# A change to a kernel

A Trainium2 kernel in raw Bass. Each change is traced through the code before it is run; then its result is given, and at the end why.

## The inputs

From the reference program:

~~~python
kernel_name = 'mk_vit_tower_d1_tok_img512_r4_1c4fde'
~~~

The reference program's inputs, by name, type and shape:

~~~text
x: float32 [8, 512, 64, 2]
L0_tok_w1: float32 [64, 8]
L0_tok_w2: float32 [64, 8]
L0_tok_w3: float32 [64, 64]
L0_tok_w4: float32 [64, 8]
L0_tok_w5: float32 [64, 8]
L0_tok_w6: float32 [64, 64]
L0_tok_w7: float32 [64, 8]
L0_tok_w8: float32 [64, 8]
L0_tok_w9: float32 [64, 64]
L0_tok_w10: float32 [64, 8]
L0_tok_w11: float32 [64, 8]
L0_tok_w12: float32 [64, 64]
L0_tok_alpha: float32 [1]
L0_tok_gamma: float32 [1]
L0_attn_norm_g: float32 [128]
L0_attn_norm_b: float32 [128]
L0_attn_W_in: float32 [256, 128]
L0_attn_W_res: float32 [256, 256]
L0_attn_A: float32 [256]
L0_attn_W_B: float32 [256, 128]
L0_attn_w_delta: float32 [128]
L0_attn_b_delta: float32 []
L0_attn_ro_g: float32 [256]
L0_attn_ro_b: float32 [256]
L0_attn_W_ro: float32 [128, 256]
L0_attn_b_ro: float32 [128]
L0_attn_W_gate: float32 [128, 128]
L0_attn_b_gate: float32 [128]
L0_ffn_Wa: float32 [3, 160, 160]
L0_ffn_ba: float32 [3, 160]
L0_ffn_Ws: float32 [3, 160, 160]
L0_ffn_bs: float32 [3, 160]
~~~

## The kernel

This version passes the check below. Parts that the changes do not touch are left out, as marked.

~~~python
from contextlib import ExitStack
import numpy as np
import concourse.bass as bass
from concourse import mybir
F32 = mybir.dt.float32
F16 = mybir.dt.float16
BF16 = mybir.dt.bfloat16
I32 = mybir.dt.int32
ALU = mybir.AluOpType
ACT = mybir.ActivationFunctionType
AX_X = mybir.AxisListType.X
B, L, C = 8, 512, 64
D = C // 8
P = 128
NA = 4
NQ = L // P
NT = NQ * B
H = 256
NH = H // P
# ... lines 20 to 22 left out
AHEAD = 9
ROW = P // NA
STACK = 3
PV = C + 2
# ... lines 27 to 31 left out
MATS = COLS_AT + 3 * NH + 3
# ... lines 33 to 41 left out
def build(nc, x, w_wall, w_mats, w_rows, out):
    ctx = ExitStack()
    with ctx:
        def sb(name, shape, dt=F32):
            return ctx.enter_context(nc.sbuf_tensor(name, shape, dt))
        def sem(name):
            return ctx.enter_context(nc.semaphore(name))
# ... lines 49 to 53 left out
        mats = sb("mats", [P, MATS])
        res_raw = mats[:, 0:NH * H]
        in_raw = mats[:, 512:768]
        b_raw = mats[:, 768:1024]
        ro_raw = mats[:, 1024:1280].rearrange("p (m k) -> p m k", m=NH)
        gate_t = mats[:, GATE_AT:GATE_AT + P + 1]
        a_cols, ro_g_cols, ro_b_cols = (mats[:, COLS_AT + n * NH:COLS_AT + n * NH + NH] for n in range(3))
        cols = mats[:, COLS_AT + 3 * NH:COLS_AT + 3 * NH + 3]
# ... lines 62 to 73 left out
        b_t = sb("b_t", [P, H])
# ... lines 75 to 83 left out
        SSM_LEN = NH * (NQ + 1) * B * P
        keep = sb("keep", [P, SSM_LEN + 2 * P])
        values = keep[:, 0:B * NQ * NA * VW // 2].bitcast(F16).rearrange("p (n a w) -> p n a w", a=NA, w=VW)
        q_stack = keep[:, B * NQ * NA * VW // 2:B * NQ * NA * VW // 2 + B * L // 2].bitcast(F16).rearrange("p (b l) -> p b l", b=B)
# ... lines 88 to 118 left out
        x_hat = sb("x_hat", [P, P])
        x_hat_t = sb("x_hat_t", [P, P])
        gate_pre = sb("gate_pre", [P, P])
        h_all = sb("h_all", [P, NT, P])
        gate_all = sb("gate_all", [P, NT, P])
# ... lines 124 to 131 stand in the diff
        kp_hi = kp[:, :].bitcast(BF16).rearrange("p (m b two) -> p m b two", m=NH, two=2)[:, :, :, 1]
        kp_lo = sb("kp_lo", [P, NH * B], F16)
        carry_id = sb("carry_id", [P, P], F16)
        carry_id_top = sb("carry_id_top", [P, P], BF16)
        keep_row = sb("keep_row", [P, P])
        delta = sb("delta", [P, NT])
        sp_tmp = sb("sp_tmp", [P, 3, NT])
# ... lines 139 to 146 left out
        ssm = keep[:, 0:SSM_LEN].rearrange("p (m q n) -> p m q n", m=NH, q=NQ + 1)
# ... lines 148 to 152 left out
        PS = ctx.enter_context(nc.psum_tensor("PS", [P, 8, 512], F32))
        PRE = [PS[:, i, :].rearrange("p (r m t b) -> p r m t b", r=REGIONS, m=NH, b=B) for i in range(2)]
        X = [PS[:, 2 + a, :] for a in range(NA)]
        TURNED16 = X[0].bitcast(F16)[:, 0:P]
        OUT = PS[:, 6, 0:NA * PV].rearrange("p (a w) -> p a w", a=NA)
# ... lines 158 to 163 stand in the diff
        x_loaded = [sem(f"x_loaded_{b}") for b in range(B)]
        const_ready = sem("const_ready")
        ballast_ready = sem("ballast_ready")
        bounds_turned = sem("bounds_turned")
        bounds_spread = sem("bounds_spread")
# ... lines 169 to 178 left out
        b_t_ready = sem("b_t_ready")
# ... lines 180 to 215 left out
        xn_ready = sem("xn_ready")
        gated = sem("gated")
        gate_raw = sem("gate_raw")
# ... lines 219 to 226 left out
        sigma_ready = sem("sigma_ready")
        sigma_half = sem("sigma_half")
        sp_step = sem("sp_step")
        sp_ready = sem("sp_ready")
        k_cols_free = sem("k_cols_free")
# ... lines 232 to 238 stand in the diff
        r_mean_ready = sem("r_mean_ready")
        r_squared = sem("r_squared")
        r_var_ready = sem("r_var_ready")
        r_dev_ready = sem("r_dev_ready")
        readout_scaled = sem("readout_scaled")
# ... lines 244 to 262 left out
        FREE, TWO_FREE, FOUR_FREE, EIGHT_FREE, ROWS_FREE = 1, 2, 4, 8, NH * B
# ... lines 264 to 267 left out
        def tiles_at(work, p, newest):
            for lag in range(3):
                j = newest - lag
                if 0 <= j < NT:
                    work(p + STEPS * lag, j)
        def of_a(p, first, step):
            a = (p - first) // step
            return a if 0 <= a < NA and p == first + a * step else None
# ... lines 276 to 279 left out
        def over_border(j):
            return j >= AHEAD and (j - AHEAD) % REGIONS == REGIONS - 1
        def half_q(c):
            return c // 2
        FIRST_DECAY = NT - AHEAD + 1
        FIRST_READ = FIRST_DECAY + 1
        LAGS = 5
        IN_SCAN = (BODIES - FIRST_READ) * 4
        FULL = NT - B
        SPLIT = NT - B + B // 2
# ... lines 290 to 295 stand in the diff
        def gate_of(j):
            return gate_all[:, j, :] if j < FULL else gate_last[:, j - FULL, :]
        sums_last = [one[:, FULL:NT, :] for one in (h_all, gate_all)]
        def last_quarter(j):
            pair, late = (j - FULL) % (B // 2), (j - FULL) // (B // 2)
            return pair * 2 * P + late * P
        def fed_for(j):
            return (j // 4 if j < FULL else 2 * (NQ - 1) + (j - FULL) // 2 if j < SPLIT else 2 * NQ - 1) * 8 + 8
        def body_readouts(readout, t, i):
            n = (i - FIRST_READ) * 4 + t // 4
            active = range(LAGS) if not isinstance(i, int) else range(min(LAGS, n + 1))
            readout(t % 4, n, (t // 4) % 2, active)
        def rest_of_readouts(readout):
            for n in range(IN_SCAN, NT + LAGS - 1):
                for u in range(4):
                    readout(u, n, n % 2, range(max(0, n - NT + 1), LAGS), alone=True)
# ... lines 312 to 317 left out
        block = ctx.enter_context(nc.Block())
        @block.sync
        def _(sp):
            sp.dma_start(wall[:, :], w_wall).then_inc(wall_loaded, 16)
            for b in range(B):
# ... lines 323 to 328 stand in the diff
                    sp.dma_start(h_last[rows_to, half * B // 2:half * B // 2 + B // 2, :],
                                 h_all[rows_from, FULL + side:NT:2, :]).then_inc(halves_moved, 16)
            sp.wait_ge(gate_scaled, NT)
            for half in range(2):
                for side in range(2):
                    rows_to, rows_from = (slice(n * HALF, n * HALF + HALF) for n in (side, half))
                    sp.dma_start(gate_last[rows_to, half * B // 2:half * B // 2 + B // 2, :],
                                 gate_all[rows_from, FULL + side:NT:2, :]).then_inc(halves_moved, 16)
            for j in range(0, FULL):
                sp.wait_ge(r_out, j + 1)
                sp.dma_start(out_v[:, tile_q(j):tile_q(j) + 1, j % B:j % B + 1, :], gate_all[:, j:j + 1, :]).then_inc(out_done, 16)
            for j in range(FULL, NT):
                sp.wait_ge(r_out, j + 1)
                pair = (j - FULL) % (B // 2)
                first = L - P + (j - FULL) // (B // 2) * HALF
                for side in range(2):
                    sp.dma_start(out[2 * pair + side, first:first + HALF, :], gate_last[side * HALF:side * HALF + HALF, j - FULL, :]
                                 ).then_inc(out_done, 16)
            sp.wait_ge(out_done, 16 * (NT + B))
        @block.gpsimd
        def _(pool):
            g = nc.gpsimd
            for one in start_free:
                pool.sem_inc(one, FREE)
            for two in start_two_free:
                pool.sem_inc(two, TWO_FREE)
            for eight in (read_piece, ssm_done):
                pool.sem_inc(eight, EIGHT_FREE)
# ... lines 357 to 371 left out
            g.memset(xn[:, :, 0:1], 0.0)
# ... lines 373 to 377 left out
            def root(first, last, n):
                pool.wait_ge(sc_step, n)
                g.tensor_tensor(s_two[:, first:last], s_col[:, first:last], minus_half[:, :].to_broadcast([P, last - first]), ALU.pow
# ... lines 381 to 390 left out
            def gate_scale(j):
                pool.wait_ge(norm_ready, j + 1)
                if j > 1:
                    pool.wait_ge(gate_raw, j - 1)
# ... lines 395 to 397 left out
            def work(p, j):
                i = j + p // STEPS - AHEAD
# ... lines 400 to 405 left out
            def mixes():
                pool.wait_ge(mix_made, 1)
                pool.wait_ge(scaled, 2)
                for b in range(B):
                    last = g.tensor_scalar(mix_s[:, b, :], mix[:, :], inv_s[:, b:b + 1], None, ALU.mult)
                last.then_inc(mix_ready, 1)
# ... lines 412 to 419 left out
            for j in range(AHEAD - 1):
# ... lines 421 to 424 left out
            for i in range(FIRST_DECAY):
                for p in range(STEPS):
                    tiles_at(work, p, i + AHEAD)
            def readout(u, n, e, active, alone=False):
                def blend_ends(j):
# ... lines 430 to 437 left out
                    g.tensor_tensor(now, r_base, r_diff, ALU.add).then_inc(h2_ready, 1)
                if 3 in active and u == 0 and n <= IN_SCAN:
                    blend_ends(n - 3)
                if 1 in active and u == 2:
                    j = n - 1
                    pool.wait_ge(r_squared, 2 * j + 2)
                    g.tensor_tensor(r_var[:, :], r_ss[:, 1 - e, :], r_eps[:, :], ALU.add).then_inc(r_var_ready, 1)
# ... lines 445 to 448 left out
                if 3 in active and u == 2:
# ... lines 450 to 454 left out
                    g.tensor_tensor(ln_small[:, s, 0:1], ln_mv[:, s, 1:2], eps_col[:, :], ALU.add).then_inc(ln_var_ready, 1)
# ... lines 456 to 462 left out
                if 2 in active and u == 3 and not alone:
# ... lines 464 to 470 left out
                    g.tensor_tensor(r_base, r_act[:, e, 1, :], now, ALU.add).then_inc(r_base_ready, 1)
            pool.wait_ge(h_ready, NT)
            pool.wait_ge(gate_scaled, NT)
# ... lines 474 to 481 left out
        def _(act):
            a_ = nc.scalar
            act.dma_start(mats[:, :], w_mats).then_inc(mats_loaded, 16)
            act.dma_start(rows[:, :], w_rows.to_broadcast([P, ROWS])).then_inc(rows_loaded, 16)
            act.preload_act_table(ACT.Exp)
            def square(b):
                act.wait_ge(x_loaded[b], 16)
                a_.activation(h_all[:, b * NQ:b * NQ + NQ, :].rearrange("p n c -> p (n c)"), x_t[:, b, :], ACT.Square, accum_out=energy[:, b:b + 1]).then_inc(squared, 1)
            def evacuate(b, k):
# ... lines 491 to 493 left out
                if k < 2:
                    if b > 0:
                        act.wait_ge(stacked, n - 3)
                    a_.activation(rounded[:, k, :], PS[:, n % 2, :], ACT.Identity, scale=sign_s[:, k, b:b + 1],
                                  bias=k_bias[:, b:b + 1] if k else 0.0).then_inc(rounded_ready, 1)
                else:
                    if n == 2:
                        act.wait_ge(const_ready, 3)
                    v1 = values[:, b * NQ + 2 * (k - 2):b * NQ + 2 * (k - 2) + 2, :, 0:C].rearrange("p n a c -> p (n a) c")
                    a_.activation(v1, PS[:, n % 2, :].rearrange("p (a c) -> p a c", c=C), ACT.Identity, scale=s_col[:, b:b + 1]
# ... lines 504 to 508 left out
            def weights_of(j, a):
# ... lines 510 to 513 left out
                a_.activation(prob[:, a, :], X[a], ACT.Exp, scale=e_of[j % B])
            def high_part(j, a):
                if j > 0:
                    act.wait_ge(pv_done, (j - 1) * NA + a + 1)
                a_.activation(prob_hi[:, a, :], X[a], ACT.Exp, scale=e_of[j % B]).then_inc(prob_ready, 1)
            def heads(j):
                act.wait_ge(coef_ready, j + 1)
                for k in range(2):
                    last = a_.activation(o_mul[:, k, :], OUT[:, 2 * k, 0:C], ACT.Copy, scale=coef[:, 2 * k:2 * k + 1])
                last.then_inc(o_ready, 1)
            def hat_taken(j):
# ... lines 525 to 528 left out
                a_.activation(x_hat_t[:, :], MISC[:, 0:P], ACT.Copy).then_inc(hat_copied, 1)
                a_.activation(xn[:, b, 1 + q * P:1 + q * P + P], MISC[:, 0:P], ACT.Identity, scale=cols[:, 0:1], bias=cols[:, 1:2]
                              ).then_inc(xn_ready, 1)
            def gate_tanh(j):
                act.wait_ge(gate_raw, j + 1)
                a_.activation(gate_all[:, j, :], gate_pre[:, :], ACT.Tanh, scale=0.5).then_inc(gate_ready, 1)
            def gate_half(j):
                act.wait_ge(gate_ready, j + 1)
                a_.activation(gate_all[:, j, :], gate_all[:, j, :], ACT.Identity, scale=0.5, bias=half_col[:, :]).then_inc(gate_scaled, 1)
            def work(p, j):
                a = of_a(p, 8, 2)
                if a is not None:
                    weights_of(j, a)
                a = of_a(p, 9, 2)
                if a is not None:
# ... lines 544 to 546 left out
                if p == (30 if j == NT - 1 else hat_slot(33, j)) and j >= AHEAD - 1:
                    gate_tanh(j)
                if p == (31 if j == NT - 1 else hat_slot(36, j)) and j >= AHEAD - 1:
                    gate_half(j)
            def scan(t, i, r):
                act.wait_ge(pre_ready, i * STEPS + (t + 1))
                pre = PRE[t % 2][:, r, :, t // 2, :]
                a_.activation(y16[:, :].rearrange("p (m b) -> p m b", m=NH), pre, ACT.Tanh, scale=back).then_inc(y16_ready, 1)
                a_.activation(ys[:, :, bass.ds(i * STEPS + (1 + t), 1)].rearrange("p (m b) o -> p m (b o)", m=NH), pre,
                              ACT.Tanh, scale=back).then_inc(acted, 1)
                a_.activation(kp[:, :].rearrange("p (m b) -> p m b", m=NH), pre, ACT.Copy, scale=keep_scale
# ... lines 558 to 567 left out
            for j in range(AHEAD - 1):
# ... lines 569 to 594 left out
            for p in range(8, STEPS):
                work(p, AHEAD - 1)
                if p == 13:
                    gate_tanh(AHEAD - 2)
            act.wait_ge(wt_ready, 2)
            back = act.alloc_register("back")
# ... lines 601 to 611 stand in the diff
                    tiles_at(work, t, i + AHEAD)
            def decay(n):
                c, m = n // 2, n % 2
                act.wait_ge(spread, 4 * c + 4)
                a_.activation(ssm[:, m, 1 + c // 2, (c % 2) * 4 * P:(c % 2) * 4 * P + 4 * P], PS[:, 2 + c % 4, :], ACT.Exp,
                              scale=a_cols[:, m:m + 1]).then_inc(decayed, 1)
            def readout(u, n, e, active, alone=False):
                def norm(j, s):
# ... lines 620 to 622 left out
                    a_.activation(gate_of(j),
                                  h_of(j), ACT.Identity,
                                  scale=ln_small[:, s, 0:1], bias=ln_small[:, s, 2:3]).then_inc(r_out, 1)
                def gelu(j):
                    act.wait_ge(readout_scaled, j + 1 + TWO_FREE)
                    act.wait_ge(h2_ready, j - 1 + TWO_FREE)
                    a_.activation(r_act[:, e, :, :], r_pre[:, e, :, :], ACT.Gelu).then_inc(r_gelu, 1)
                def mean_of(j, r, e):
                    act.wait_ge(read_piece, j * 4 + 2 * r + 2 + EIGHT_FREE)
                    a_.activation(r_mean[:, e, r:r + 1], PS[:, read_banks(j, e) + r, 3 * P:3 * P + 1], ACT.Copy).then_inc(r_mean_ready, 1)
                def spread_of(j, r, e):
# ... lines 634 to 636 left out
                    pairs = PS[:, read_banks(j, e) + r, 0:NH * P].rearrange("p (m n) -> p m n", m=NH)
                    a_.activation(r_sq, pairs, ACT.Square, bias=r_mean[:, e, r:r + 1], accum_out=r_ss[:, e, r:r + 1]
# ... lines 639 to 647 left out
                    mean_of(n, 0, e)
                if 4 in active and u == 3:
                    norm(n - 4, e)
            act.wait_ge(sp_step, 4)
            a_.activation(sp_tmp[:, 0, FULL:NT], sp_tmp[:, 0, FULL:NT], ACT.Exp, scale=-1.0).then_inc(sp_ready, 1)
# ... lines 653 to 658 stand in the diff
            for i in range(FIRST_READ, BODIES):
                for t in range(STEPS):
                    scan(t, i, i % REGIONS)
                    if i == FIRST_READ and t < 2:
                        decay(STEPS - 2 + t)
                    if i == FIRST_READ and t == 2:
# ... lines 665 to 668 left out
        def _(dve):
# ... lines 670 to 675 left out
            def patterns():
# ... lines 677 to 679 left out
                for k, (row, size) in enumerate(((STACK + 2 * D, D), (STACK + D, D), (0, STACK - 1), (STACK - 1, 1))):
                    v.reduce_sum(picked[:, k, :], at[:, :, row:row + size], AX_X)
                seq(v.tensor_scalar(picks[:, 0, 0, 0:1], ident[:, 0:1], 1.0, None, ALU.mult))
                seq(v.reduce_sum(pat[:, :], picked[:, :, :], AX_X))
                v.tensor_scalar(sign[:, :], pat[:, 0:2], 2.0, -1.0, ALU.mult, ALU.add)
# ... lines 685 to 694 left out
            def squared_scales(first, last, group):
                dve.wait_ge(energy_summed, group + 1)
                v.tensor_scalar(s_col[:, first:last], MISC[:, first:last], col_max[:, :], 4.0, ALU.mult, ALU.max).then_inc(sc_step, 1)
            def scales(first, last, group):
                size = last - first
                at = slice(first, last)
# ... lines 701 to 710 left out
                v.scalar_tensor_tensor(k_bias[:, at], up[:, at], -1.0, shift_pat[:, :].to_broadcast([P, size]), ALU.mult, ALU.add)
                v.scalar_tensor_tensor(e_col[:, at], inv_s[:, at], float(D) ** -0.5, inv_s[:, at], ALU.mult, ALU.mult
                                       ).then_inc(scaled, 1)
            def stack(b, k):
                n_ = b * 4 + k
                dve.wait_ge(rounded_ready, n_ + 1)
                if k < 2:
                    out_, exact = (q_stack, k_stack)[k][:, b, :], pick_s[:, k, b:b + 1]
                    v.scalar_tensor_tensor(out_, PS[:, n_ % 2, :], exact, rounded[:, k, :], ALU.mult, ALU.subtract).then_inc(stacked, 1)
                else:
                    vals = values[:, b * NQ + 2 * (k - 2):b * NQ + 2 * (k - 2) + 2, :, :].rearrange("p n a w -> p (n a) w")
                    v.scalar_tensor_tensor(vals[:, :, PV:VW], PS[:, n_ % 2, :].rearrange("p (a c) -> p a c", c=C), s_col[:, b:b + 1],
# ... lines 723 to 726 left out
            def row_bounds():
# ... lines 728 to 731 left out
                v.scalar_tensor_tensor(setup[:, 18:19], setup[:, 20:21], NORM_MAX, setup[:, 21:22], ALU.mult, ALU.add
# ... lines 733 to 738 left out
            def input_rows(t, i):
                if (t, i) == (9, 0):
                    v.tensor_scalar(inv_a[:, :], a_row, 1e-8, None, ALU.add).then_inc(inv_a_step, 1)
# ... lines 742 to 746 left out
                if (t, i) == (6, 3):
                    dve.wait_ge(inv_a_step, 5)
                    v.scalar_tensor_tensor(b_t[:, :], b_raw, -1.0, inv_a[:, :], ALU.mult, ALU.mult).then_inc(b_t_ready, 1)
            def readout_gains():
                for m in range(NH):
                    last = v.tensor_scalar(ro_s[:, m, :], ro_raw[:, m, :], ro_g_cols[:, m:m + 1], float(H) ** 0.5, ALU.mult, ALU.mult)
                last.then_inc(ro_scaled, 1)
# ... lines 754 to 794 left out
            def readout_weights():
# ... lines 796 to 800 left out
                v.tensor_tensor(ro_row[:, :], PS[:, 0, P:2 * P], b_ro_row, ALU.add).then_inc(wt_ready, 1)
# ... lines 802 to 824 left out
            def queries(j):
                b, q = j % B, j // B
                dve.wait_ge(shift_turned, j + 1)
                v.tensor_tensor(q_tile[:, :], TURNED16, q_stack[:, b, q * P:q * P + P], ALU.add).then_inc(q_ready, 1)
# ... lines 829 to 832 left out
            def head_sums(j):
                dve.wait_ge(o_ready, j + 1)
                for k in range(2):
                    last = v.scalar_tensor_tensor(h_all[:, j, k * C:k * C + C], OUT[:, 2 * k + 1, 0:C], coef[:, 2 * k + 1:2 * k + 2],
                                                  o_mul[:, k, :], ALU.mult, ALU.add)
                last.then_inc(h_ready, 1)
            def moments(j):
# ... lines 840 to 848 left out
                v.tensor_scalar(small[:, sl, 1:2], mean_var[:, sl, 1:2], EPS, None, ALU.add).then_inc(stat_ready, 1)
# ... lines 850 to 856 left out
            def hat_copy(j):
# ... lines 858 to 860 left out
                v.tensor_copy(x_hat_t[:, :], MISC[:, 0:P]).then_inc(hat_copied, 1)
            def normed(j):
                b, q = j % B, j // B
                v.tensor_scalar(xn[:, b, 1 + q * P:1 + q * P + P], MISC[:, 0:P], cols[:, 0:1], cols[:, 1:2], ALU.mult, ALU.add).then_inc(xn_ready, 1)
            def difference(j):
                b, q = j % B, j // B
                now, last = (xn[:, b, 1 + q * P - back:1 + q * P - back + P] for back in range(2))
                dst = xd[:, :].rearrange("p (q t b) -> p q t b", q=2, b=B)
                dve.wait_ge(xn_ready, j + 1)
                v.scalar_tensor_tensor(dst[:, q % 2, :, b], last, -KEEP, now, ALU.mult, ALU.add).then_inc(xd_ready, 1)
            def gate_in(j):
# ... lines 872 to 876 left out
                v.scalar_tensor_tensor(gate_pre[:, :], MISC[:, 0:P], small[:, j % 2, 4:5], b_gate_row, ALU.mult, ALU.add
                                       ).then_inc(gate_raw, 1)
# ... lines 879 to 918 left out
            def softplus_step(k, cols, step, exp_ready):
# ... lines 920 to 924 left out
                if k == 0:
                    one = v.tensor_scalar(z, z, setup[:, 12:13], None, ALU.add)
                elif k == 1:
                    one = v.tensor_scalar(square, z, -1.0, None, ALU.mult)
                elif k == 2:
                    one = v.tensor_scalar(delta[:, cols], z, 0.0, None, ALU.max)
                elif k == 3:
                    one = v.tensor_tensor(small_exp, z, square, ALU.max)
                elif k == 4:
                    one = v.tensor_scalar(square, small_exp, 2.0, None, ALU.add)
                elif k == 5:
                    one = v.reciprocal(square, square)
                elif k == 6:
                    one = v.tensor_tensor(ratio, small_exp, square, ALU.mult)
                elif k == 7:
                    one = v.tensor_tensor(square, ratio, ratio, ALU.mult)
                elif k == 8:
                    one = v.tensor_scalar(series, square, 1.0 / 15, None, ALU.mult)
                elif k < 15:
                    one = v.scalar_tensor_tensor(series, series, 1.0 / (2 * (15 - k) + 1), square, ALU.add, ALU.mult)
                elif k == 15:
                    one = v.scalar_tensor_tensor(series, series, 1.0, ratio, ALU.add, ALU.mult)
                else:
                    one = v.scalar_tensor_tensor(delta[:, cols], series, 2.0, delta[:, cols], ALU.mult, ALU.add)
                one.then_inc(step, 1)
            def softplus_first(t, i):
# ... lines 951 to 953 left out
                if (t, i) == (5, 16):
                    dve.wait_ge(gate_raw, FULL)
# ... lines 956 to 959 left out
            def softplus(t, i):
# ... lines 961 to 963 left out
                if (t, i) == (14, FIRST_DECAY - 1):
                    dve.wait_ge(gate_raw, NT)
# ... lines 966 to 972 left out
            def sigma_row(m, j, at, size, done):
                col = tile_q(j) * P + at
                row = ys[:, bass.ds(m * B + j % B, 1), bass.ds(col + 1, size)].rearrange("p o n -> p (o n)")
                v.tensor_tensor_scan(row, keep_row[:, 0:size], row, ys[:, bass.ds(m * B + j % B, 1), bass.ds(col, 1)]
                                     .rearrange("p o n -> p (o n)"), ALU.mult, ALU.add).then_inc(done, 1)
# ... lines 978 to 1005 left out
            def last_sums(n, at, size, done):
# ... lines 1007 to 1009 left out
                first = raw[:, 0:1] if at == 0 else dst[:, (at - 1) // HALF, (at - 1) % HALF:(at - 1) % HALF + 1]
                v.tensor_tensor_scan(dst[:, at // HALF, at % HALF:at % HALF + size], keep_row[:, 0:size], raw[:, 1 + at:1 + at + size], first,
                                     ALU.mult, ALU.add).then_inc(done, 1)
            def half(n):
                dve.wait_ge(sigma_ready, (FULL - B + n // NH) * NH + NH + ROWS_FREE)
                last_sums(n, 0, HALF, sigma_half)
            def third(n):
                dve.wait_ge(sigma_half, n + 1)
                last_sums(n, HALF, THIRD, sigma_third)
# ... lines 1019 to 1040 left out
            for j in range(AHEAD - 1):
# ... lines 1042 to 1083 left out
            hat(AHEAD - 2)
            hat_copy(AHEAD - 2)
            normed(AHEAD - 2)
            difference(AHEAD - 2)
            readout_weights()
            gate_in(AHEAD - 2)
            for a in range(NA - 1):
                low_part(AHEAD - 1, a)
            for i in range(FIRST_DECAY):
                for t in range(STEPS):
# ... lines 1094 to 1096 left out
                    tiles_at(work, t, i + AHEAD)
# ... lines 1098 to 1102 left out
            def scale_reads(j, r, e):
                dve.wait_ge(r_dev_ready, j + 1 + FREE)
                dve.wait_ge(r_gelu, j - 1 + TWO_FREE)
                return v.scalar_tensor_tensor(r_pre[:, e, r, :], PS[:, read_banks(j, e) + r, 2 * P:3 * P],
                                              r_dev[:, e, r:r + 1], ro_row[:, :], ALU.mult, ALU.add)
            def ssm_row(s, c):
                if half_q(c) == NQ - 1:
                    row = c % 2 * 4 + s % 4
# ... lines 1111 to 1116 stand in the diff
                elif not (isinstance(c, int) and c == 0):
# ... lines 1118 to 1125 stand in the diff
            def recur(s, c):
                m, k = s // 4, s % 4
                n = c * 8 + s
# ... lines 1129 to 1143 stand in the diff
                dve.wait_ge(h2_ready, j + TWO_FREE)
                v.tensor_tensor(r_diff, r_act[:, e, 0, :], r_act[:, e, 1, :], ALU.subtract).then_inc(r_diff_ready, 1)
                v.tensor_tensor(r_base, r_act[:, e, 1, :], now, ALU.add).then_inc(r_base_ready, 1)
                dve.wait_ge(r_diff_ready, j + 1)
                dve.wait_ge(gate_scaled, NT)
# ... lines 1149 to 1152 left out
                v.tensor_tensor(now, r_base, r_diff, ALU.add).then_inc(h2_ready, 1)
            def readout(u, n, e, active, alone=False):
                if 0 in active and alone and u < 2:
                    for row in range(2):
                        n_row = (n - SPLIT) * 4 + u * 2 + row
                        dve.wait_ge(sigma_third, n_row + 1)
                        last_sums(n_row, HALF + THIRD, THIRD, sigma_last)
# ... lines 1160 to 1176 left out
            dve.wait_ge(pv_done, NA * NT)
            v.memset(ssm[:, :, 0, :].rearrange("p m (b n) -> p m b n", b=B)[:, :, :, P - 1:P], 0.0).then_inc(ssm_zeroed, 1)
            dve.wait_ge(ssm_zeroed, 1)
            for t in range(STEPS):
                scan(t, FIRST_DECAY, FIRST_DECAY % REGIONS)
                sigma(t, FIRST_DECAY)
                softplus(t, FIRST_DECAY)
                if t >= 4:
                    dve.wait_ge(decayed, 2 if t < 8 else 4)
                    feed((t - 4) % 8, (t - 4) // 8)
            for i in range(FIRST_READ, BODIES):
                for t in range(STEPS):
                    scan(t, i, i % REGIONS)
                    sigma(t, i)
                    if i == FIRST_READ and t == 3:
                        dve.wait_ge(decayed, 2 * 2 * NQ)
                    n = (i - FIRST_READ) * 4 + t // 4
                    if t % 4 == 0 and n > 1:
                        scale_reads(n - 2, 1, n % 2).then_inc(readout_scaled, 1)
                    f = FED_EARLY + (i - FIRST_READ) * 8 + t // 2
                    if t % 2 == 0 and f <= 8 * 2 * NQ:
                        recur((f - 1) % 8, (f - 1) // 8)
                    elif t % 2 == 1 and f < 8 * 2 * NQ:
# ... lines 1200 to 1203 left out
        def _(pe):
            t_ = nc.tensor
            def project(b, k):
                n = b * 4 + k
                bank = PS[:, n % 2, :]
# ... lines 1209 to 1212 left out
                if k < 2:
                    t_.matmul(bank, wall[:, k * P:k * P + P], x_t[:, b, :], start=True, stop=True).then_inc(projected, 1)
                else:
                    for one in range(2):
                        at = (2 * (k - 2) + one) * P
                        last = t_.matmul(bank[:, one * H:one * H + H], x_t[:, b, at:at + P], wall[:, 2 * P:], start=one == 0, stop=True,
                                         skip_group_check=True)
                    last.then_inc(projected, 1)
            def sum_energy(first, last, group):
                pe.wait_ge(squared, last)
                t_.matmul(MISC[:, first:last], ones[:, :], energy[:, first:last], start=True, stop=True).then_inc(energy_summed, 1)
            def sum_readout():
                pe.wait_ge(ro_scaled, 1)
                pe.wait_ge(stacked, 4 * B)
                for m in range(NH):
                    t_.matmul(PS[:, 0, 0:P], ones[:, :], ro_s[:, m, :], start=m == 0, stop=m == 1, skip_group_check=True)
                for m in range(NH):
                    last = t_.matmul(PS[:, 0, P:2 * P], ro_b_cols[:, m:m + 1].to_broadcast([P, P]), ro_raw[:, m, :], start=False, stop=m == 1,
                                     skip_group_check=True)
                last.then_inc(ro_summed, 1)
            def keep_clock(bank, size=512):
                t_.matmul(bank[:, 0:size], ident16[:, :], ballast[:, 0:size], start=True, stop=True, skip_group_check=True)
            def clock_bank(n, times):
                pe.wait_ge(stacked, 4 * B - 1 + n)
                for one in range(times):
                    keep_clock(PS[:, n, :])
            def rows(a):
                return slice(a * ROW, a * ROW + ROW)
            def score(j, a):
# ... lines 1242 to 1246 left out
                t_.matmul(X[a], q_stack[rows(a), b, q * P:q * P + P], k_stack[rows(a), b, :], start=True, stop=True
                          ).then_inc(scored, 1)
            def turn_shift(j):
                pe.wait_ge(shift_ready, j + 1)
                t_.transpose(TURNED16, shift_rows[:, :], ident16[:, :]).then_inc(shift_turned, 1)
            def turn_scores(j):
                b = j % B
                pe.wait_ge(q_ready, j + 1)
                for k in range(NQ):
                    for a in range(NA):
                        last = t_.matmul(X[a][:, k * P:k * P + P], k_stack[rows(a), b, k * P:k * P + P], q_tile[rows(a), :],
                                         start=k == 0, stop=k == NQ - 1, skip_group_check=True)
                last.then_inc(turned_ready, 1)
            def weigh_high(j, a):
# ... lines 1261 to 1266 left out
                for k in range(NQ):
                    lhs, vals = prob_hi[:, a, k * P:k * P + P], values[:, b * NQ + k, a, :]
                    t_.matmul(OUT[:, a, :], lhs, vals[:, 0:PV], start=a == 0 and k == 0, stop=False, skip_group_check=True)
                    t_.matmul(OUT[:, a, 0:C], lhs, vals[:, PV:VW], start=False, stop=False, skip_group_check=True)
            def weigh_low(j, a):
                b = j % B
                pe.wait_ge(prob_lo_ready, j * NA + a + 1)
                for k in range(NQ):
                    last = t_.matmul(OUT[:, a, :], prob_lo[:, a, k * P:k * P + P], values[:, b * NQ + k, a, 0:PV], start=False,
                                     stop=a == NA - 1 and k == NQ - 1, skip_group_check=True)
                last.then_inc(pv_done, 1)
            def turn_hat(j):
                pe.wait_ge(hat_ready, j + 1)
                if j > 0:
                    pe.wait_ge(gate_raw, j)
                t_.transpose(MISC[:, 0:P], x_hat[:, :], ident[:, :]).then_inc(hat_turned, 1)
            def gate(j):
                pe.wait_ge(hat_copied, j + 1)
                pe.wait_ge(xn_ready, j + 1)
                t_.matmul(MISC[:, 0:P + 1], x_hat_t[:, :], gate_t, start=True, stop=True).then_inc(gated, 1)
            def work(p, j):
# ... lines 1288 to 1294 left out
                for a in range(NA):
                    if p == ((12, 14, 18, 18) if over_border(j) else (12, 14, 15, 18) if j < AHEAD else (11, 13, 16, 18))[a]:
# ... lines 1297 to 1304 left out
            def scan(t, i, r):
                n = i * STEPS + (t + 1)
                dst = PRE[t % 2][:, r, :, t // 2, :]
                def spread_out(wts, st):
                    for k in range(NH):
                        for m in range(NH):
                            t_.matmul(dst[:, m, :], wts[:, k, m * P:m * P + P], st[:, k * B:k * B + B], start=False, stop=False,
                                      skip_group_check=True)
                pe.wait_ge(y16_ready, n)
                spread_out(res_hi, y16)
                spread_out(res_lo, y16)
# ... lines 1316 to 1322 stand in the diff
                spread_out(res_hi, y_lo)
                pe.wait_ge(kp_lo_ready, n)
                t_.matmul(dst, carry_id[:, :], kp_lo[:, :].rearrange("p (m b) -> p m b", m=NH), start=False, stop=True,
                          skip_group_check=True).then_inc(pre_ready, 1)
            def fill(m, par, i, r, regions=2):
                src = xd[:, :].rearrange("p (i t two b) -> p i two t b", i=2 * B, two=2, b=B)
                first = i % (2 * B)
                t_.matmul(PRE[par][:, r:r + regions, m, :, :], in_t[:, m * P:m * P + P], src[:, first:first + regions, par, :, :],
                          start=r == 0 and m == 0, stop=True, skip_group_check=True)
# ... lines 1332 to 1343 left out
            def turn_bounds():
                pe.wait_ge(bounds_ready, 1)
                t_.matmul(X[1][0:3, 0:P], setup[:, 16:19], ident[:, :], start=True, stop=True).then_inc(bounds_turned, 1)
            def spread_bounds():
                pe.wait_ge(amax_ready, 1)
                pe.wait_ge(cvec_ready, 1)
                t_.matmul(SPREAD[:, 0:3], ones[0:3, :], bound_diag[0:3, :], start=True, stop=True, skip_group_check=True)
                t_.matmul(SPREAD[:, 3:4], ones[:, :], setup[:, 11:12], start=False, stop=True, skip_group_check=True
# ... lines 1352 to 1359 stand in the diff
                    if early and (t == 3 or not behind):
                        pad(SPARE, 240)
                        pad(SPARE, 220)
                elif t == 1:
                    if early and not behind:
# ... lines 1365 to 1369 left out
                        pad(X[1], 240 if t == 4 and behind else 440)
                        if t == 6 or not fill_at:
                            pad(X[1], 500)
                elif t == 7:
                    if tile:
                        pad(X[1], 150)
                elif t in (8, 9, 10):
                    if early:
                        pe.wait_ge(gate_raw, j - 1)
                        for n in range(2 if fill_at else 4):
                            pad(MISC, 245)
                elif tile and t > 10 and (t < 15 or not border):
                    pe.wait_ge(prob_ready, j * NA + 1)
                    pad(X[0], 440)
                    if t == (11 if border else 12):
                        pad(X[0], 240)
                    if t == 14 and not border:
                        pad(X[0], 440)
                if early and not tile and (4 <= t <= 7 or t >= 11):
                    pe.wait_ge(prob_ready, NT * NA)
# ... lines 1390 to 1396 left out
            t_.matmul(X[0], ones[:, :], wall_sq, start=True, stop=True).then_inc(walls_summed, 1)
# ... lines 1398 to 1414 left out
            for j in range(AHEAD - 1):
                turn_scores(j)
                if j == 0:
                    for n in range(4):
                        keep_clock(MISC, 256)
                    project(1, 0)
                    project(1, 1)
                    for n in range(8):
                        keep_clock(MISC, 256)
                if j + 1 < B:
                    project(j + 1, 2)
                if j == AHEAD - 2:
                    sum_readout()
                if j > 0:
                    pe.wait_ge(gate_raw, j - 1)
                    for n in range(4):
                        keep_clock(MISC, 256)
# ... lines 1432 to 1458 left out
                if j > 0:
                    pe.wait_ge(gate_raw, j)
                    for n in range(2):
                        keep_clock(MISC, 256)
            turn_scores(AHEAD - 1)
            for n in range(4):
                keep_clock(PS[:, 1, :])
            turn_hat(AHEAD - 2)
            for n in range(3):
                keep_clock(PS[:, 1, :])
            weigh_high(AHEAD - 1, 0)
            gate(AHEAD - 2)
            for n in range(4):
                keep_clock(PS[:, 1, :])
            weigh_high(AHEAD - 1, 1)
            for n in range(4):
                keep_clock(PS[:, 1, :])
            weigh_high(AHEAD - 1, 2)
# ... lines 1477 to 1479 left out
            fill(1, 0, 0, 0, 1)
            for i in range(FIRST_DECAY):
                for t in range(STEPS):
                    if t == 15 and i % REGIONS == REGIONS - 1:
                        pe.wait_ge(xd_ready, min(i + AHEAD, NT))
# ... lines 1485 to 1496 stand in the diff
                    pe.wait_ge(decayed, 2 * (c - 4) + 2)
                dst = PS[:, 2 + c % 4, (n % 4) * P:(n % 4) * P + P]
                if n >= FULL:
                    dst = PS[:, 2 + c % 4, :].rearrange("p (k h s n) -> p k h s n", h=2, s=2, n=HALF)[:, n % 4 // 2, :, n % 2, :]
                t_.matmul(dst, delta[:, n:n + 1].to_broadcast([P, P]), ident[:, :],
                          start=True, stop=True).then_inc(spread, 1)
            def read_one(r, m, j, e):
                bank = PS[:, read_banks(j, e) + r, :]
                if j < FULL:
                    src = ys[:, m * B + j % B, 1 + (j // B) * P:1 + (j // B) * P + P] if r == 0 else ssm[:, m, j // B + 1, (j % B) * P:(j % B) * P + P]
                else:
                    at = last_quarter(j)
                    src = sums_last[m][:, j - FULL, :] if r == 0 else ssm[:, m, NQ, at:at + P]
                if m == 0:
                    t_.transpose(bank[:, 0:P], src, ident[:, :])
                one = t_.matmul(bank[:, NH * P:NH * P + P + 1], src, ro_pair[:, m, :], start=m == 0, stop=m == NH - 1, skip_group_check=True)
                if m == 1:
                    one = t_.transpose(bank[:, P:2 * P], src, ident[:, :])
                one.then_inc(read_piece, 1)
            def readout(u, n, e, active, alone=False):
                if 1 in active and u == 0:
                    read_one(1, 1, n - 1, 1 - e)
                if 0 in active and u == 1:
# ... lines 1520 to 1525 left out
                    if alone and n == IN_SCAN:
                        pe.wait_ge(ssm_done, NT * NH + EIGHT_FREE)
# ... lines 1528 to 1531 left out
                    if alone or n < 4 or n >= FULL:
                        keep_clock(PS[:, read_banks(n, e), :])
                    read_one(0, 0, n, e)
                if 0 in active and u == 2:
                    read_one(0, 1, n, e)
                if 0 in active and u == 3:
                    pe.wait_ge(ssm_done, fed_for(n) + EIGHT_FREE)
                    if alone or n < 4 or n >= FULL:
# ... lines 1540 to 1546 stand in the diff
                scan_body(t, FIRST_DECAY, FIRST_DECAY % REGIONS)
                if t == 12:
# ... lines 1549 to 1556 stand in the diff
                    if i == FIRST_READ and t == 0:
                        pe.wait_ge(decayed, 12)
                    if i == FIRST_READ and t == 2:
                        for n in range(2):
# ... lines 1561 to 1569 stand in the diff
    get = lambda name: np.asarray(inputs[name])
    wall = np.zeros((P, 2 * P + NA * C), np.float32)
    for a, (q, k, v) in enumerate(((0, 0, 0), (0, 1, 1), (1, 1, 1), (1, 0, 0))):
        w_q, w_k, w_v = (get(f"L0_tok_w{3 * a + n + 1}") for n in range(3))
        for g in range(3):
            at = a * ROW + STACK + g * D
# ... lines 1576 to 1582 left out
    mats = np.concatenate([by_rows(attn("W_res").T), attn("W_in").T, attn("W_B").T, by_rows(attn("W_ro").T), attn("W_gate").T,
                           np.zeros((P, 1), np.float32), halves("A"), halves("ro_g"), halves("ro_b"),
# ... lines 1585 to 1587 left out
    assert mats.shape == (P, MATS)
    return {"in_wall": wall, "in_mats": np.ascontiguousarray(mats), "in_rows": rows}
# ... lines 1590 to 1600 left out
~~~

## The check

Each version is built for the chip and then run in the instruction-level simulator with its race detector on. The run must end, and the outputs must be finite and agree with the reference within bounds. A version can fail by a data race, a semaphore race, a deadlock, NaN or inf, wrong values, a read of memory that it has not written, or a refusal by the build. The simulator fills memory that was never written with NaN and refuses most reads of bytes that still belong to an earlier tile. The race detector takes semaphore waits and drains, with what follows from them, as order. Queue order serves between TensorE's matmuls and transposes, except in the row-tile case below; on another engine it does not order a compute instruction's write after an earlier compute instruction's read, whatever the distance. It also counts as data races, when nothing orders them, two engines on one PSUM bank and 32-partition quadrant, reads included; two matmuls from different row tiles of one tiling mode into one bank and quadrant; and two Pool instructions in which different Q7 cores both read or both write the same 16 partitions, the cores being counted from each operand's start partition. A wait on an engine's compute instruction covers its earlier compute instructions. Most reads of SBUF or PSUM bytes last written under another tensor's name are refused, padding included.

## Change 1, to the kernel above

~~~diff
--- before.py
+++ after.py
@@ -124,8 +124,10 @@
         xn = sb("xn", [P, B, 1 + L])
         xd = sb("xd", [P, 2 * P * B])
         z_all = sb("z_all", [P, NT])
-        h_last = sb("h_last", [P, B, P])
-        gate_last = sb("gate_last", [P, B, P])
+        last = sb("last", [P, NH, B, P])
+        h_last, gate_last = last[:, 0, :, :], last[:, 1, :, :]
+        drives = sb("drives", [P, NH, 2 * B + B // 2, P])
+        late_drives = mats[:, 0:B * P].rearrange("p (m k n) -> p m k n", m=NH, n=P)
         y16 = sb("y16", [P, NH * B], F16)
         y_lo = sb("y_lo", [P, NH * B], F16)
         kp = sb("kp", [P, NH * B])
@@ -158,6 +160,7 @@
         SPARE = PS[:, 6, NA * PV:512]
         MISC = PS[:, 7, :]
         SPREAD = MISC[:, 288:292]
+        DRIVE = MISC[:, 512 - NH * P:512]
         wall_loaded = sem("wall_loaded")
         mats_loaded = sem("mats_loaded")
         rows_loaded = sem("rows_loaded")
@@ -232,7 +235,8 @@
         spread = sem("spread")
         decayed = sem("decayed")
         ssm_zeroed = sem("ssm_zeroed")
-        ssm_fed = sem("ssm_fed")
+        drive_made = sem("drive_made")
+        drive_taken = sem("drive_taken")
         ssm_scaled = sem("ssm_scaled")
         ssm_done = sem("ssm_done")
         read_piece = sem("read_piece")
@@ -290,6 +294,22 @@
         HALF = P // 2
         THIRD = HALF // 2
         FED_EARLY = STEPS - 4
+        FIRST_DRIVE = 4
+        LATE_DRIVE = FIRST_DRIVE + AHEAD - 2
+        def drives_of(j):
+            q, b = j // B, j % B
+            if q == 0:
+                return last[:, :, b, :]
+            if j < NT - B // 2:
+                return drives[:, :, j - B, :]
+            return late_drives[:, :, b - B // 2, :]
+        def drive_count(j):
+            return 2 * j + 2 if j < LATE_DRIVE else 2 * (j - LATE_DRIVE) + 1 if j < 2 * LATE_DRIVE else j + 1
+        def early_drive(i):
+            return i - FIRST_DRIVE if FIRST_DRIVE <= i < FIRST_DRIVE + LATE_DRIVE else None
+        def late_drive(i):
+            j = i + AHEAD - 2
+            return j if LATE_DRIVE <= j < NT - 1 else None
         assert IN_SCAN == SPLIT
         def h_of(j):
             return h_all[:, j, :] if j < FULL else h_last[:, j - FULL, :]
@@ -323,6 +343,7 @@
                 sp.dma_start(x_t[:, b, :], x[:, b, :]).then_inc(x_loaded[b], 16)
             out_v = out.rearrange("b (q p) c -> p q b c", p=P)
             sp.wait_ge(h_ready, NT)
+            sp.wait_ge(ssm_done, B * NH + EIGHT_FREE)
             for half in range(2):
                 for side in range(2):
                     rows_to, rows_from = (slice(n * HALF, n * HALF + HALF) for n in (side, half))
@@ -601,11 +622,18 @@
             act.reg_load(back, setup[0:1, 7:8].bitcast(I32))
             keep_scale = act.alloc_register("keep_scale")
             act.reg_load(keep_scale, setup[0:1, 24:25].bitcast(I32))
+            def take_drive(j):
+                act.wait_ge(drive_made, drive_count(j))
+                a_.activation(drives_of(j), DRIVE.rearrange("p (m n) -> p m n", m=NH), ACT.Copy).then_inc(drive_taken, 1)
             for i in range(FIRST_DECAY):
                 for t in range(STEPS):
                     scan(t, i, i % REGIONS)
                     if t == 5 and i < AHEAD - 1:
                         gate_half(i)
+                    if t == 2 and early_drive(i - 1) is not None:
+                        take_drive(early_drive(i - 1))
+                    if t == 7 and late_drive(i) is not None:
+                        take_drive(late_drive(i))
                     if (t, i) == (7, 17):
                         act.wait_ge(sp_first, 4)
                         a_.activation(sp_tmp[:, 0, 0:FULL], sp_tmp[:, 0, 0:FULL], ACT.Exp, scale=-1.0).then_inc(sp_first_ready, 1)
@@ -653,6 +681,8 @@
             act.wait_ge(pv_done, NA * NT)
             for t in range(STEPS):
                 scan(t, FIRST_DECAY, FIRST_DECAY % REGIONS)
+                if t == 0:
+                    take_drive(NT - 1)
                 if t >= 2:
                     decay(t - 2)
             act.wait_ge(k_cols_free, 1)
@@ -1111,6 +1141,8 @@
                     pairs = ssm[:, s // 4, NQ, :].rearrange("p (k h s n) -> p k h s n", h=2, s=2, n=HALF)
                     return pairs[:, row // 2, :, row % 2, :]
                 return ssm[:, s // 4, half_q(c) + 1, (c % 2) * 4 * P + (s % 4) * P:(c % 2) * 4 * P + (s % 4) * P + P]
+            def drive_row(s, c):
+                return drives_of(half_q(c) * B + c % 2 * 4 + s % 4)[:, s // 4, :]
             def feed(s, c):
                 if s > 0:
                     recur(s - 1, c)
@@ -1118,8 +1150,8 @@
                     recur(7, c - 1)
                 feed_scaled(s, c)
             def feed_scaled(s, c):
-                dve.wait_ge(ssm_fed, c * 8 + s + 1)
-                fed = PS[:, 6 + s % 2, 0:P]
+                dve.wait_ge(drive_taken, drive_count(half_q(c) * B + c % 2 * 4 + s % 4))
+                fed = drive_row(s, c)
                 if half_q(c) == NQ - 1:
                     fed = fed.rearrange("p (h n) -> p h n", h=2)
                 v.scalar_tensor_tensor(fed, ssm_row(s, c), 1.0, fed, ALU.subtract, ALU.mult).then_inc(ssm_scaled, 1)
@@ -1129,15 +1161,16 @@
                 row = ssm_row(s, c)
                 dve.wait_ge(ssm_scaled, n + 1)
                 dve.wait_ge(ssm_done, n - 7 + EIGHT_FREE)
+                fed = drive_row(s, c)
                 first = ssm[:, m, half_q(c), (c % 2) * 4 * P + k * P + P - 1:(c % 2) * 4 * P + k * P + P]
                 if half_q(c) == NQ - 1:
-                    v.tensor_tensor_scan(row[:, 0, :], row[:, 0, :], PS[:, 6 + s % 2, 0:HALF], first, ALU.mult, ALU.add
+                    v.tensor_tensor_scan(row[:, 0, :], row[:, 0, :], fed[:, 0:HALF], first, ALU.mult, ALU.add
                                          ).then_inc(ssm_halved, 1)
                     dve.wait_ge(ssm_halved, n - 8 * 2 * (NQ - 1) + 1)
-                    v.tensor_tensor_scan(row[:, 1, :], row[:, 1, :], PS[:, 6 + s % 2, HALF:P], row[:, 0, HALF - 1:HALF], ALU.mult, ALU.add
+                    v.tensor_tensor_scan(row[:, 1, :], row[:, 1, :], fed[:, HALF:P], row[:, 0, HALF - 1:HALF], ALU.mult, ALU.add
                                          ).then_inc(ssm_done, 1)
                 else:
-                    v.tensor_tensor_scan(row, row, PS[:, 6 + s % 2, 0:P], first, ALU.mult, ALU.add).then_inc(ssm_done, 1)
+                    v.tensor_tensor_scan(row, row, fed, first, ALU.mult, ALU.add).then_inc(ssm_done, 1)
             def blend(j, e):
                 now = h_of(j)
                 dve.wait_ge(r_gelu, j + 1 + TWO_FREE)
@@ -1316,7 +1349,7 @@
                 pe.wait_ge(kp_ready, n)
                 t_.matmul(dst, carry_id_top[:, :], kp_hi, start=False, stop=False,
                           skip_group_check=True)
-                zeros = 112 if i < FIRST_DECAY else 0
+                zeros = 112 if i != FIRST_DECAY else 0
                 if zeros:
                     t_.matmul(PS[:, t % 2, 0:zeros], ident16[:, :], ballast[:, 0:zeros], start=False, stop=False, skip_group_check=True)
                 pe.wait_ge(lo_ready, n)
@@ -1352,8 +1385,27 @@
                           ).then_inc(bounds_spread, 1)
             def pad(at, size):
                 t_.matmul(at[:, 0:size], ident16[:, :], ballast[:, 0:size], start=False, stop=True, skip_group_check=True)
+            def drive(j):
+                b, q = j % B, j // B
+                pe.wait_ge(b_t_ready, 1)
+                if drive_count(j) > 1:
+                    pe.wait_ge(drive_taken, drive_count(j) - 1)
+                pe.wait_ge(xn_ready, j + 1)
+                for m in range(NH):
+                    one = t_.matmul(DRIVE[:, m * P:m * P + P], b_t[:, m * P:m * P + P], xn[:, b, 1 + q * P:1 + q * P + P],
+                                    start=True, stop=True, skip_group_check=True)
+                one.then_inc(drive_made, 1)
             def pads(t, i):
                 j = i + AHEAD
+                if t == 6 and late_drive(i) is not None:
+                    drive(late_drive(i))
+                    return
+                if t == 10 and early_drive(i) is not None:
+                    drive(early_drive(i))
+                    return
+                if t == 14 and j == NT:
+                    drive(NT - 1)
+                    return
                 tile, early, fill_at = j < NT, j <= NT, i % REGIONS < 2 and t in (4, 5, 8, 9)
                 border, behind = i % REGIONS == REGIONS - 1, i % REGIONS == 0
                 if t in (2, 3):
@@ -1485,12 +1537,6 @@
                     scan_body(t, i, i % REGIONS)
                     pads(t, i)
                     tiles_at(work, t, i + AHEAD)
-            def feed(s, c):
-                m, k = s // 4, s % 4
-                pe.wait_ge(ssm_done, c * 8 + (s - 1) + EIGHT_FREE)
-                t_.matmul(PS[:, 6 + s % 2, 0:P], b_t[:, m * P:m * P + P],
-                          xn[:, (c % 2) * 4 + k, 1 + half_q(c) * P:1 + half_q(c) * P + P],
-                          start=True, stop=True).then_inc(ssm_fed, 1)
             def spread_delta(n):
                 c = n // 4
                 if c >= 4:
@@ -1540,7 +1586,6 @@
                         keep_clock(PS[:, read_banks(n, e) + 1, :])
                     read_one(1, 0, n, e)
             pe.wait_ge(pv_done, NA * NT)
-            pe.wait_ge(b_t_ready, 1)
             pe.sem_inc(k_cols_free, 1)
             pe.wait_ge(sp_first, 17)
             for t in range(STEPS):
@@ -1549,8 +1594,6 @@
                     pe.wait_ge(sp_step, 17)
                 spread_delta(2 * t)
                 spread_delta(2 * t + 1)
-                if t >= 4:
-                    feed((t - 4) % 8, (t - 4) // 8)
             for i in range(FIRST_READ, BODIES):
                 for t in range(STEPS):
                     scan_body(t, i, i % REGIONS)
@@ -1561,9 +1604,6 @@
                             keep_clock(PS[:, 3, :])
                     if i == FIRST_READ and t == 4:
                         pe.wait_ge(decayed, 2 * 2 * NQ)
-                    f = FED_EARLY + (i - FIRST_READ) * 8 + t // 2
-                    if t % 2 == 0 and f < 8 * 2 * NQ:
-                        feed(f % 8, f // 8)
                     body_readouts(readout, t, i)
             rest_of_readouts(readout)
 def pack(inputs):
~~~

### Trace

1. Hunks in order.
- Buffers: `h_last` and `gate_last` become halves of `last`. `drives` [P,2,20,P] is new, and `late_drives` is a view of `mats[:, 0:1024]`.
- `DRIVE` is bank 7, columns 256 to 511.
- Semaphores: `ssm_fed` goes; `drive_made` and `drive_taken` come.
- Index helpers `drives_of`, `drive_count`, `early_drive`, `late_drive`.
- The DMA on sync waits for `ssm_done` before filling `h_last`.
- ACT gets `take_drive` at t 2 and t 7 of the bodies, and at t 0 of body 24.
- DVE `feed_scaled` and `recur` use SBUF rows in place of banks 6 and 7.
- PE: `zeros` also from body 25; `drive` inside `pads` at t 6, 10, 14; `feed` and the trailing `b_t_ready` wait removed.

2. Constants. `FED_EARLY = STEPS - 4` and the loops imply STEPS 16; NT 32, FIRST_DECAY 24, BODIES 32, IN_SCAN 28, SPLIT 28, FULL 24. LATE_DRIVE = 4 + 9 - 2 = 11.

3. Do the counts follow issue order? PE, body 4: t 6 gives `late_drive` 11, count 2*0+1 = 1; t 10 gives tile 0, count 2. Body 5: tile 12 count 3, tile 1 count 4. Body 14: tile 21 count 21, tile 10 count 22. Body 15: tile 22, count 23, and `early_drive(15)` is None. Body 23: tile 30, count 31; t 14 with j == NT gives tile 31, count 32. On ACT: body 4 t 7 takes 11, body 5 t 2 takes 0, body 5 t 7 takes 12, up to body 15 t 2 taking 10, then t 7 taking 22, body 23 t 7 taking 30, and body 24 t 0 taking 31. Both orders and the counts agree.

4. Can the pair deadlock? `drive` at body 5 t 6 needs `drive_taken` 2, which ACT gives after scan(2). PE's scan(6) already needs ACT's scan(6), so this is behind it. ACT's wait at t 7 is for a drive issued right after PE's scan(6). Body 4 t 6 needs `b_t_ready`, given by DVE at (6, 3). `xn_ready` j+1 for j = i+7: ACT's `gate_tanh` of that tile sits at base slot 33, t 1 of the body, and needs its `gate_raw`, which follows `xn_ready`. The helper `hat_slot` is left out. No printed cycle.

5. Where do the rows land? Tiles 0 to 7: `last[:, :, b, :]`. Tiles 8 to 27: indices 0 to 19 of 20. Tiles 28 to 31: k 0 to 3 of 2*4*128 = 1024 columns, exactly `mats[:, 0:1024]`. No slot is shared or out of range.

6. Does `late_drives` destroy live weights? First write is tile 28, body 21 t 7. `b_raw` is read by DVE at (6, 3); `b_t_ready` to PE to `drive_made` orders ACT behind it. `res_raw` and `in_raw` lie in 0:768; the printed scan and fill read `res_hi`, `res_lo` and `in_t`, and ACT waits `wt_ready` 2 before the scan. The definition of `in_t` is left out. `ro_raw`, `gate_t` and `cols` start at 1024 or later. The name remains `mats`, so ownership is unchanged.

7. Is `last` overwritten too soon? The DMA waits `ssm_done` 16 + 8. Recurrences 0 to 15 are c 0 and 1, quarter 0, tiles 0 to 7, both m. The last of them is the last reader of those rows on DVE, and that wait covers the earlier scaling writes. Could the delay deadlock? Recurrence 15 runs in body 25. The last-quarter sums need columns from 385 to 448, so body 28; their DMA wait is left out. No printed wait demands the halves sooner.

8. DVE data. `feed_scaled` waits `drive_taken` for exactly its tile; in place it writes (decay - 1) * drive in SBUF. Both inputs are full-partition SBUF, legal. For the last quarter `fed` is reshaped to [P,2,64], matching `ssm_row`. `recur` waits `ssm_scaled` n+1 and reads `fed[:, 0:HALF]` then `fed[:, HALF:P]`. The former product is kept. `decayed` 2 covers c 0 and 4 covers c 1, unchanged.

9. Bank 7 writes. Two `start=True` matmuls go to separate columns of the bank. The Trainium skill's PSUM page says such a start clears bits over the bank, not data; nothing in MISC accumulates across them: `gate` and `turn_hat` start themselves, and pads reach only column 245. Columns 256 to 511 stay intact until read.

10. Bank 7 against ACT's read. After `take_drive` at t 7, PE pads MISC at t 8, without a `drive_taken` wait. Question: unordered? PE's scan(8) first waits `y16_ready` from ACT's scan(8), issued after `take_drive`; a wait on an instruction covers earlier ones. Closed. At t 2, PE's next MISC write is at t 6, behind scan(6). Closed for printed writers.

11. Bank 7 against DVE reads. ACT at t 2: `gate_tanh(i+7)` at t 1 waited `gate_raw`, so `gate_in` is finished, provided the slot is not later. Tile i+8 must be turned after the MISC pads of t 8 to 10, which those pads already require to be free. `drive` at t 10 stands in place of such a pad, after the t 8 wait on `gate_raw`. `drive` at t 6 is behind ACT's t 1 wait through `y16_ready`.

12. Body 23, t 14: `drive(31)` waits `drive_taken` and `xn_ready` 32, not `gate_raw` 32. ACT's `gate_tanh(31)` is at p 30, after its scan(14). Does PE write bank 7 while DVE's `gate_in(31)` reads? If `gate_in` precedes DVE's scan(14), PE's wait on `kp_lo_ready` covers it, if DVE gives it; if PE's `gate(31)` comes after these pads, `xn_ready` covers the earlier reads. Only `gate` at p at most 29 with `gate_in` at 30 would leave it open. Those slots are left out, so no fault is shown.

13. Removed lines. PE's `ssm_done` waits in `feed` guarded banks 6 and 7, which DVE no longer reads. Readouts keep `ssm_done` of `fed_for(n)`. `b_t_ready` is inside `drive`. `pads` returning early at t 6 drops a wait that is left out, though t 4 and 5 share that branch.

14. `zeros` from body 25 adds zero to columns 0:112 in the same place and form as in bodies before 24, between the same waits.

15. Space: `drives` adds 2*20*128*4 = 20480 B per partition. The total cannot be formed from the printed lines.

16. Weighing: counts, slots and lifetimes close. The riskiest access is the `drive(31)` write to bank 7 beside `gate_in(31)`, closed only if `pe.wait_ge(kp_lo_ready, n)` or `pe.wait_ge(xn_ready, j + 1)` falls as in step 12. Next comes space. The forecast is a pass, with a data race as the main alternative.

Verdict before the run: it passes the check (chance of passing: 73 in 100).

### Result

The version failed with a data race.

~~~text
PsumBankConflict: PSUM bank conflict (core 0): PE WRITE(PS) and the earlier Activation READ(PS) both use PSUM bank 7, partitions 0-31, and nothing orders them: the earlier instruction is Activation instruction #424 and engine PE is only synchronized with Activation instructions through #423.
Prior Instruction I-1908 : ACT Activation wait:S[drive_made]>=1 out=[dt.float32@drives_set+384:[[5120, 128], [2560, 2], [1, 128]]] in=[dt.float32@PS_set+3840:[[4096, 128], [1, 256]], 0, 1, 0] func=ActivationFunctionType.Copy  update:S[drive_taken]++1
Current Instruction I-12730 :  PE Matmult wait:S[gate_raw]>=12 out=[dt.float32@PS_set+3584:[[4096, 128], [1, 245]]] in=[dt.float16@ballast_set:[[512, 128], [1, 245]], dt.float16@ident16_set:[[128, 128], [1, 128]]] start_tensor_calc=False stop_tensor_calc=True tile_size=(128, 128) tile_position=(0, 0) 
~~~

## Trying a fix

The message's PE write waits `gate_raw` >= 12; in `pads`, `j - 1` = 12 gives j 13, body 4, and size 245 is the MISC pad of t 8. The Activation read, #424, waits `drive_made` >= 1: `take_drive(11)` at t 7. Step 10 closed this pair wrongly. ACT's `scan` waits `pre_ready` n, which PE's `scan` of the same t gives after waiting `y16_ready` n; that count therefore comes from ACT's previous scan, likely with an initial increment. PE's scan(8) thus covers ACT's scan(7), through #423, but not the `take_drive` behind it. The new t 7 read set this off. PE must wait for that `drive_taken` count before the pad; waiting there keeps both schedules. Both early takes and drives are already guarded: `drive` waits for the preceding take.

~~~diff
--- before.py
+++ after.py
@@ -1429,4 +1429,6 @@
                     if early:
                         pe.wait_ge(gate_raw, j - 1)
+                        if late_drive(i) is not None:
+                            pe.wait_ge(drive_taken, drive_count(late_drive(i)))
                         for n in range(2 if fill_at else 4):
                             pad(MISC, 245)
~~~

In bodies 4 to 23 the t 8 pads now follow that body's late take, with count 1 in body 4 and 31 in body 23. The take needs only PE's t 6 drive and scan(7), both earlier, so the wait should not deadlock. The next `drive_taken` increment needs a later drive. Hidden faults remain possible at the t 2 take, at `drive(31)` beside `gate_in(31)`, or in the left-out definition of `in_t`; a pass is still likelier. Chance of passing: 70 in 100.

The patched version failed with a data race.

~~~text
PsumBankConflict: PSUM bank conflict (core 0): DVE READ(PS) and the earlier PE WRITE(PS) both use PSUM bank 7, partitions 0-31, and nothing orders them: the earlier instruction is PE instruction #8871 and engine DVE is only synchronized with PE instructions through #8854. Two engines may not access one 2048-byte PSUM bank within the same 32-partition quadrant at the same time, reads included and whether or not their bytes overlap (here partitions 0-127 on PE and 0-127 on DVE): the bank is one single-ported RAM per partition and the hardware does not arbitrate. On trn2 the NEFF runs to completion and NRT reports TRAINIUM_NC_ERROR_TYPE_PSUM_COLLISION (NRT_EXEC_COMPLETED_WITH_ERR, code 1004), a colliding read can return corrupted data and a colliding Activation or DVE write is mostly dropped; measured for every pairing of a PE write, an Activation read or write and a DVE read or write in one block, clean across quadrants and across banks. Order the two with a semaphore wait, or put them on different banks. (neuron-cc's scheduler fences such pairs, in a pass concourse does not run; Tile 
~~~

### A second try, on top of the first

The first fault, body 4's t 8 pad, is gone; another that it hid now shows. The message, cut at its end, has a DVE read of bank 7 beside PE write #8871, DVE being ordered only through #8854. The gap of 17 is the fifteen matmuls of `scan` and the two of `drive`, so #8854 is likely `gate(31)` at body 23 t 13 and the read `gate_in(31)`; a rough instruction total agrees. This is the pair step 12 asked about: `drive(NT - 1)` at t 14 waits `drive_taken` 31 and `xn_ready` 32, neither following `gate_in(31)`. Change 1 set it off by placing that drive there. PE must wait for `gate_raw` NT first. The other drives need nothing: t 10 follows the t 8 `gate_raw` wait, and those at t 6 follow ACT's `gate_tanh`.

~~~diff
--- before.py
+++ after.py
@@ -1405,4 +1405,5 @@
                     return
                 if t == 14 and j == NT:
+                    pe.wait_ge(gate_raw, NT)
                     drive(NT - 1)
                     return
~~~

The `gate_raw` NT wait puts the drive after `gate_in(31)`. Deadlock is unlikely: DVE's softplus waits the same count at (14, 23) and ACT's `gate_tanh(31)` sits at p 30, so `gate_in(31)` cannot need a later PE step than scan(14), which precedes the drive. Gate 31 must already be issued, as the instruction gap indicates. Bodies 24 onward have not yet been shown clean: the readouts, SBUF rows and left-out `in_t` remain the risk, but a pass is likelier. Chance of passing: 80 in 100.

The patched version passed the check.

The run confirms both waits under the simulator; the version was not run on a chip. The patch cures both faults, giving up the pads' overlap with the late take and `drive(31)`'s overlap with `gate_in(31)`. Try 1's "`drive` waits for the preceding take" speaks of ACT's read alone; it gives no order after DVE's read, and that try had left `drive(31)` open. Try 2's "`gate_in(31)` cannot need a later PE step than scan(14)" does not follow from the waits it names: PE's `work` at t 14 comes after the drive and is not behind ACT's `gate_tanh(31)`, so a `gate(31)` there would have made the new wait a deadlock. The run, which ended, excludes that. Naming `gate(31)` guessed at left-out lines, as did the instruction total. No further place shows a fault.

## Why change 1 failed

The rule is on the Trainium skill's PSUM page: two engines on one bank and quadrant collide even at disjoint columns, here 0:245 and 256:512. It measured error 1004 and wrong reads, so a chip would be harmed whenever the accesses overlap. The second fault falls under the same rule: `xn_ready` marks an earlier stage than `gate_in`. Before the change ACT read no `DRIVE`, and PE's `feed` wrote bank 7 only from body 24 on.

The trace in hindsight. Step 10 went wrong: "PE's scan(8) first waits `y16_ready` from ACT's scan(8), issued after `take_drive`". Equal values n were taken for the same step, though `act.wait_ge(pre_ready, i * STEPS + (t + 1))` would make that reading a deadlock.

Step 4 repeats the error ("PE's scan(6) already needs ACT's scan(6)"; it needs scan(5)), yet its finding of no deadlock holds. The t 2 take in step 10 stays closed, since scan(6) reaches ACT scan(5).

Step 12 asked the right question about `drive(31)` and `gate_in(31)`, and step 16 ranked it the riskiest access, but neither closure held: the second run failed on a DVE read of bank 7, and the patched version, which adds `pe.wait_ge(gate_raw, NT)` before that drive, passed. The printed softplus wait `dve.wait_ge(gate_raw, NT)` at (14, `FIRST_DECAY - 1`) bounds where `gate_in(31)` can stand; step 12 did not use it. Its "If `gate_in` precedes DVE's scan(14), PE's wait on `kp_lo_ready` covers it" has the same error as step 10: PE waits for `kp_lo_ready` n before it gives `pre_ready` n, so if DVE's scan gives that count from ACT's `kp`, in lines left out, it comes from scan(13), and a `gate_in` between scan(13) and scan(14) is not covered. "Only `gate` at p at most 29 with `gate_in` at 30 would leave it open" falls with it.

Step 13's "banks 6 and 7, which DVE no longer reads" is true only of the fed rows: `head_sums` still reads bank 6 and `gate_in` bank 7.

To carry over. When a new PSUM read or write is put behind one step of a cross-engine recurrence, work out which step's instruction meets the other engine's nth wait, then check every other engine's access to that bank in the same quadrants, padding matmuls included, against that lag. Any wait relied on must follow the access itself, not an earlier stage of the same tile.
